# A change to a kernel

A Trainium2 kernel in Tile. Each change is traced through the code before it is run; then its result is given, and at the end why.

## The inputs

From the reference program:

~~~python
kernel_name = 'mk_gps_d2_gnn_r16_9b443a'
~~~

The reference program's inputs, by name, type and shape:

~~~text
x: float32 [625, 1024]
src: int32 [10000]
dst: int32 [10000]
L0_gnn_rms_w: float32 [1024]
L0_gnn_W_down: float32 [1024, 256]
L0_gnn_Wl: float32 [256, 256]
L0_gnn_Wr: float32 [256, 256]
L0_gnn_att: float32 [4, 64]
L0_gnn_W_up: float32 [256, 1024]
L0_mix_W_q: float32 [1024, 1024]
L0_mix_b_q: float32 [1024]
L0_mix_W_k: float32 [1024, 1024]
L0_mix_b_k: float32 [1024]
L0_mix_W_v: float32 [1024, 1024]
L0_mix_b_v: float32 [1024]
L0_mix_W_o: float32 [1024, 1024]
L0_mix_b_o: float32 [1024]
L0_ffn_w_gate: float32 [256, 1024]
L0_ffn_w_up: float32 [256, 1024]
L0_ffn_w_down: float32 [1024, 256]
L1_gnn_W_self0: float32 [1024, 1024]
L1_gnn_W_neigh0: float32 [1024, 1024]
L1_gnn_b0: float32 [1024]
L1_gnn_W_self1: float32 [1024, 1024]
L1_gnn_W_neigh1: float32 [1024, 1024]
L1_gnn_b1: float32 [1024]
L1_mix_Wq: float32 [1024, 1024]
L1_mix_bq: float32 [1024]
L1_mix_Wk: float32 [1024, 1024]
L1_mix_bk: float32 [1024]
L1_mix_Wv: float32 [1024, 1024]
L1_mix_bv: float32 [1024]
L1_mix_Wo: float32 [1024, 1024]
L1_mix_bo: float32 [1024]
L1_ffn_g1: float32 [1024]
L1_ffn_g2: float32 [1024]
L1_ffn_Wq: float32 [1024, 1024]
L1_ffn_Wkc: float32 [256, 1024]
L1_ffn_Wvc: float32 [256, 1024]
L1_ffn_Wo: float32 [1024, 1024]
L1_ffn_Wr: float32 [8, 1024]
L1_ffn_expert_bias: float32 [8]
L1_ffn_sW1: float32 [1024, 1024]
L1_ffn_sW2: float32 [1024, 1024]
L1_ffn_sW3: float32 [1024, 1024]
L1_ffn_eW1: float32 [8, 1024, 1024]
L1_ffn_eW2: float32 [8, 1024, 1024]
L1_ffn_eW3: float32 [8, 1024, 1024]
~~~

## The kernel

This version passes the check below. Parts that the changes do not touch are left out, as marked.

~~~python
from contextlib import ExitStack
import concourse.bass as bass
import concourse.tile as tile
from concourse import mybir
from concourse.masks import make_identity
from concourse._compat import with_exitstack
FP = mybir.dt.float32
BF = mybir.dt.bfloat16
HF = mybir.dt.float16
I32 = mybir.dt.int32
AF = mybir.ActivationFunctionType
ALU = mybir.AluOpType
# ... lines 13 to 16 left out
NT = 5
P = 125
NP = 626
HN = 313
# ... lines 21 to 23 left out
EF = E // 128
ER = E - EF * 128
D = 1024
KC = D // 128
NE = 8
NB = 17
# ... lines 30 to 34 left out
def gps_kernel(ctx: ExitStack, tc: tile.TileContext, w: dict, out: bass.AP):
    nc = tc.nc
    const = ctx.enter_context(tc.tile_pool(name="const", bufs=1))
    dram = ctx.enter_context(tc.tile_pool(name="dram", bufs=1, space=DRAM))
    psums = []
    def ps1(name):
        pool, n = psums[-1]
        return pool.tile([128, 512], FP, tag="ps1", name=name, bufs=n)
    def ps2(name):
        return psums[-1][0].tile([128, 2, 512], FP, tag="ps2", name=name, bufs=3)
    ident = const.tile([128, 128], FP, name="ident")
    make_identity(nc, ident)
# ... lines 47 to 54 left out
    turn = [0]
    def copy(dst, src):
        turn[0] ^= 1
        if turn[0]:
            nc.vector.tensor_copy(dst, src)
        else:
            nc.scalar.activation(dst, src, AF.Copy)
    def rows(pool, src, lo, n, tag, bufs=2):
# ... lines 63 to 75 left out
    def group(dst, pairs):
        for i, (lhsT, rhs) in enumerate(pairs):
            nc.tensor.matmul(dst, lhsT=lhsT, rhs=rhs, start=(i == 0), stop=(i == len(pairs) - 1))
    def feat(name, pairs):
        p = ps2(name)
        for h in range(2):
            group(p[:, h, :HN], [(a, b[:, h * HN:(h + 1) * HN]) for a, b in pairs])
# ... lines 83 to 85 left out
    def nodes(t):
        return slice(t * P, (t + 1) * P)
    def pad(T):
        nc.vector.memset(T[:, :, N:NP], 0.0)
    def transpose_in(T, t, src, finish=None):
        for h in range(2):
            p = ps1("ptr").rearrange("p (c n) -> p c n", c=4)
            for c in range(4):
                k = 4 * h + c
                nc.tensor.transpose(p[:, c, :P], src[:, k * 128:(k + 1) * 128], ident[:P, :P])
            dst = T[:, 4 * h:4 * h + 4, nodes(t)]
            if finish is None:
                copy(dst, p[:, :, :P])
            else:
                finish(dst, p[:, :, :P], h)
# ... lines 101 to 103 left out
    def norm_stats(pool):
# ... lines 105 to 112 left out
        nc.scalar.activation(rstd, mv[:, :, 1], AF.Sqrt, bias=eps_ln[:P], scale=1.0)
        nc.vector.reciprocal(rstd, rstd)
        return mv, rstd
    def normed(dst, t, stats):
        mv, rstd = stats
        nc.vector.tensor_scalar(dst, x[:, t, :], mv[:, t, 0:1], rstd[:, t:t + 1],
                                op0=ALU.subtract, op1=ALU.mult)
    def rms(dst, src, scratch):
        nc.scalar.activation(scratch, src, AF.Square, accum_out=dst)
        nc.scalar.activation(dst, dst, AF.Sqrt, bias=eps_6[:P], scale=1.0 / D)
# ... lines 123 to 127 left out
    class Stream:
        def __init__(self):
            self.open = []
        def __call__(self, prep=None, pe=None, after=None, after2=None):
            if prep is not None:
                prep()
            for steps in self.open:
                if steps:
                    steps.pop(0)()
# ... lines 137 to 140 left out
        def flush(self):
            while self.open:
                self()
                self.open = [steps for steps in self.open if steps]
    wpool = graph.enter_context(tc.tile_pool(name="w", bufs=6))
    big = graph.enter_context(tc.tile_pool(name="big", bufs=2))
    midp = graph.enter_context(tc.tile_pool(name="mid", bufs=4))
    mix = graph.enter_context(tc.tile_pool(name="mix", bufs=1))
# ... lines 149 to 152 left out
    do = Stream()
    hold = {}
    def mid(shape, name):
        return midp.tile(shape, FP, tag="mid", name=name)
    def bigT(name):
        return big.tile([128, KC, NP], FP, tag="big", name=name, padded_shape=[128, KC, 640])
    class LinearAttention:
        def __init__(self, xnT, names, bq, work, rows_on):
            self.xnT, self.names, self.work, self.rows_on = xnT, names, work, rows_on
# ... lines 162 to 168 left out
        def half(self, c):
# ... lines 170 to 172 left out
            self.kf = mid([P, NT, 512], "kf")
            self.v = mid([P, NT, 4, 129], "v")
            nc.gpsimd.memset(self.v[:, :, :, 128:129], 1.0)
            self.kv.append(mix.tile([128, 4, 256], FP, tag="kv", name="kv", bufs=2))
        def key(self, t):
            kf, bk, wk = self.kf, self.bk, self.wk
            def pe():
                hold["pk", t] = ps1("pk")
                group(hold["pk", t][:P], [(self.xnT[:, k, nodes(t)], wk(k)) for k in range(KC)])
            def after():
                kb = mix.tile([P, 512], FP, tag="kb", name="kb", bufs=1)
                nc.vector.tensor_tensor(kb, hold.pop(("pk", t))[:P], bk[:P], op=ALU.add)
                ke = mix.tile([P, 512], FP, tag="ke", name="ke", bufs=1)
                nc.scalar.activation(ke, kb, AF.Exp)
                nc.scalar.activation(kb, kb, AF.Relu)
                hold["k", t] = ke, kb
            def after2():
                ke, kb = hold.pop(("k", t))
                nc.vector.scalar_tensor_tensor(kf[:, t, :], ke, 1.0, kb, op0=ALU.min, op1=ALU.add)
            do(None, pe, after, after2)
            self.work(6.9)
        def value(self, t):
            v, bv, wv = self.v, self.bv, self.wv
            def pe():
                hold["pv", t] = ps1("pv")
                group(hold["pv", t][:P], [(self.xnT[:, k, nodes(t)], wv(k)) for k in range(KC)])
            def after():
                nc.vector.tensor_tensor(v[:, t, :, 0:128],
                                        hold.pop(("pv", t))[:P].rearrange("p (a b) -> p a b", a=4),
                                        bv[:P].rearrange("p (a b) -> p a b", a=4), op=ALU.add)
            do(None, pe, after)
            self.work(6.9)
        def states(self):
            kf, v, kv = self.kf, self.v, self.kv[-1]
            def state(a):
                def pe():
                    hold["pkv", a] = ps1("pkv")
                    group(hold["pkv", a][:, :129], [(kf[:, t, a * 128:(a + 1) * 128], v[:, t, a, :])
                                                    for t in range(NT)])
                def after():
                    pkv = hold.pop(("pkv", a))
# ... lines 214 to 217 left out
                do(None, pe, after)
                self.work(3.0)
            return [lambda a=a: state(a) for a in range(4)]
        def query(self, m):
# ... lines 222 to 224 left out
            def pe():
                hold["pq"] = feat("pq", [(wq(k, m % 4 * 128, 128), self.xnT[:, k, :]) for k in range(KC)])
# ... lines 227 to 234 left out
            do(None, pe, after)
            self.work(8.5)
        def answer(self, m, oT):
            kv, a = self.kv[m // 4], m % 4
            def pe():
                hold["pdo"] = [feat("pd", [(kv[:, a, 128:256], hold["qf", m])]),
                               feat("po", [(kv[:, a, 0:128], hold["qf", m])])]
            def after():
                pd, po = hold["pdo"]
                z = mix.tile([128, NP], FP, tag="qe", name="z", bufs=1)
                nc.vector.tensor_scalar(halves(z), pd, 1e-6, None, op0=ALU.add)
                nc.vector.reciprocal(z, z)
                nc.vector.tensor_tensor(halves(oT[:, m, :]), po, halves(z), op=ALU.mult)
            do(None, pe, after)
            self.work(3.5)
    with ExitStack() as st0:
# ... lines 251 to 255 left out
        xnT = bigT("xnT")
        with ExitStack() as edges:
# ... lines 258 to 270 left out
            wd = wpool.tile([128, KC, 256], FP, tag="w", name="wd")
            nc.sync.dma_start(out=wd, in_=w["W_down"].rearrange("(k p) n -> p k n", p=128))
            for t in range(1, NT):
                rows_dma(nc.sync, xin[:, t, :], xrows[t])
            wlr = wpool.tile([128, 2, 512], FP, tag="w", name="wlr")
            nc.sync.dma_start(out=wlr[:, :, 0:256], in_=w["gat_Wl"].rearrange("(k p) n -> p k n", p=128))
            nc.sync.dma_start(out=wlr[:, :, 256:512], in_=w["gat_Wr"].rearrange("(k p) n -> p k n", p=128))
# ... lines 278 to 295 left out
            at = pool.tile([128, EN], I32, name="at")
            nc.vector.scalar_tensor_tensor(at, df, float(N), sf, op0=ALU.mult, op1=ALU.add)
            pad(xnT)
            nc.vector.memset(xl1[:, :, :, 64:65], 1.0)
            rwb = rw.unsqueeze(2).to_broadcast([128, KC, 256])
            counting = iter([(lo, hi, t) for lo, hi in ((0, 27), (27, 53), (53, EN)) for t in range(lo, hi)])
            part = {}
            def count():
                lo, hi, t = next(counting, (0, 0, 0))
                if not hi:
                    return False
                def prep():
                    od = pool.tile([128, HN + 1], BF, tag="od", name="od", bufs=3)
                    nc.vector.tensor_scalar(od, places[:, 0:HN + 1], dm[:, t:t + 1], up[:, t:t + 1],
                                            op0=ALU.is_equal, op1=ALU.mult)
                    os = pool.tile([128, NP], BF, tag="os", name="os", bufs=3)
                    nc.vector.tensor_scalar(os, places, sf[:, t:t + 1], None, op0=ALU.is_equal)
                    part["od"], part["os"] = od, os
                def pe():
                    if t == lo:
                        part["pc"] = psums[-1][0].tile([128, NT, 512], FP, tag="pct", name="pct", bufs=1)
                    for j in range(NT):
                        nc.tensor.matmul(part["pc"][:P, j, :HN], lhsT=part["os"][:, nodes(j)],
                                         rhs=part["od"][:, :HN], start=(t == lo), stop=(t == hi - 1))
                def decode():
                    for j in range(0, NT, 2):
                        js = slice(j, min(j + 2, NT))
                        n = js.stop - j
                        low, high, v = CT[:, js, 0:HN], CT[:, js, HN:NP], part["pc"][:P, js, :HN]
                        u = pool.tile([P, 2, HN], FP, tag="u", name="u", bufs=1)[:, 0:n, :]
                        nc.vector.tensor_scalar(u, v, 1728.0, BIG, op0=ALU.subtract, op1=ALU.add)
                        nc.vector.tensor_scalar(u, u, BIG, None, op0=ALU.subtract)
                        if lo == 0:
                            nc.vector.tensor_tensor(low, v, u, op=ALU.subtract)
                            nc.vector.tensor_scalar(high, u, 1.0 / 4096, None, op0=ALU.mult)
                        else:
                            nc.vector.scalar_tensor_tensor(high, u, 1.0 / 4096, high, op0=ALU.mult, op1=ALU.add)
                            nc.vector.tensor_tensor(u, v, u, op=ALU.subtract)
                            nc.vector.tensor_tensor(low, low, u, op=ALU.add)
                    if hi == EN:
                        for s in range(NT):
                            nc.vector.tensor_tensor(CT[:, s, nodes(s)], CT[:, s, nodes(s)], ident[:P, :P],
                                                    op=ALU.add)
                do(prep, pe, decode if t == hi - 1 else None)
                return True
            xlr = mid([P, NT, 512], "xlr")
# ... lines 342 to 345 left out
            r0 = pool.tile([P, NT], FP, name="r0")
            def norm(t):
                st = pool.tile([P, 2, 6], FP, tag="st", name="st", bufs=2)
                for h in range(2):
                    nc.vector.bn_stats(st[:, h, :], xin[:, t, h * 512:(h + 1) * 512])
                nc.vector.bn_aggr(mv[:, t, :], st)
                rs = rstd[:, t:t + 1]
                nc.scalar.activation(rs, mv[:, t, 1:2], AF.Sqrt, bias=eps_ln[:P], scale=1.0)
                nc.vector.reciprocal(rs, rs)
                nc.vector.tensor_scalar(xin[:, t, :], xin[:, t, :], mv[:, t, 0:1], rs,
                                        op0=ALU.subtract, op1=ALU.mult)
            def turn_x(t):
                do(None, lambda: transpose_in(xnT, t, xin[:, t, :]))
            def down(t):
                def prep():
                    rr, rs = r0[:, t:t + 1], rstd[:, t:t + 1]
                    nc.vector.scalar_tensor_tensor(rr, mv[:, t, 1:2], rs, rs, op0=ALU.mult, op1=ALU.mult)
# ... lines 363 to 407 stand in the diff
            def score(dst, m, n, p):
                nc.vector.scalar_tensor_tensor(m, m, 0.2, m, op0=ALU.mult, op1=ALU.max)
                nc.vector.tensor_tensor(m, m, att[0:p].unsqueeze(1).to_broadcast([p, n, 256]), op=ALU.mult)
                nc.vector.tensor_reduce(dst, m.rearrange("p t (h e) -> p t h e", h=4), AX.X, ALU.add)
            es = pool.tile([128, EN, 4], FP, name="es")
            G = 2
            groups = [(lo, min(G, EF - lo), 128) for lo in range(0, EF, G)] + [(EF, 1, ER)]
            ab = {}
            def gather(g, j):
                lo, n, p = groups[g]
                if j == 0:
# ... lines 419 to 424 left out
            def score_group(g):
                lo, n, p = groups[g]
                a, b = ab.pop(g)
# ... lines 428 to 430 left out
            def scatter(g, j):
                lo, n, p = groups[g]
# ... lines 433 to 437 left out
            own = pool.tile([P, NT, 4], FP, name="own")
            def self_loops():
                for t in range(NT):
                    m = pool.tile([P, 1, 256], FP, tag="xd", name="gs", bufs=2)
                    nc.vector.tensor_tensor(m[:, 0, :], xlr[:, t, 0:256], xlr[:, t, 256:512], op=ALU.add)
                    score(own[:, t:t + 1, :], m, 1, P)
                    nc.vector.tensor_copy(xl1[:, t, :, 0:64],
                                          xlr[:, t, 0:256].rearrange("p (h e) -> p h e", h=4))
                diagonal = scores[0:N * (N + 1), :].rearrange("(d s) h -> d s h", s=N + 1)[:, 0, :]
                for t in range(NT):
                    rows_dma(nc.scalar, diagonal[nodes(t), :], own[:, t, :])
# ... lines 449 to 455 stand in the diff
                        self_loops()
                    if 1 <= g <= len(groups):
                        score_group(g - 1)
                    for j in range(G):
                        if g < len(groups):
                            gather(g, j)
                        if g >= 2:
                            scatter(g - 2, j)
            lin = LinearAttention(xnT, ("L0_Wq", "L0_Wk", "L0_bk", "L0_Wv", "L0_bv"), w["L0_bq"], work, nc.sync)
            work(0.0)
            states = []
            for c in range(2):
                lin.half(c)
                for t in range(NT):
                    for f in (lin.key, lin.value):
                        f(t)
                        for _ in range(6 if c == 0 else 0):
                            if count():
                                work(1.1)
                while count():
                    work(1.1)
# ... lines 477 to 480 left out
            do.flush()
            psA.close()
            psums.pop()
            psB = ctx.enter_context(tc.tile_pool(name="psB", bufs=1, space=PSUM, reuse_waits="tile"))
            psums.append((psB, 2))
            oT = bigT("oT")
            wo = []
            lin.query(0)
            for f in states[1]:
                f()
            for m in range(KC):
                if m + 1 < KC:
                    lin.query(m + 1)
                lin.answer(m, oT)
                if m == 3 or m == 7:
# ... lines 496 to 502 stand in the diff
        wu = wpool.tile([128, 2, D], FP, tag="w", name="wu")
        nc.sync.dma_start(out=wu, in_=w["W_up"].rearrange("(k p) n -> p k n", p=128))
        for t in range(NT):
            rows_dma(nc.sync, x[:, t, :], xrows[t])
        stage = big.tile([128, 5 * D], FP, tag="big", name="stage")
        stage3 = mid([128, 2, D], "stage3")
        for i, name in enumerate(("w_gate", "w_up")):
            nc.sync.dma_start(out=stage[:, i * 2 * D:(i + 1) * 2 * D].rearrange("p (k n) -> p k n", k=KC),
                              in_=w[name].rearrange("(k p) n -> p k n", p=128))
        nc.sync.dma_start(out=stage3, in_=w["w_down"].rearrange("(k p) n -> p k n", p=128))
        bo_t = stage[:, 4 * D:5 * D]
        nc.sync.dma_start(out=bo_t, in_=w["L0_bo"].to_broadcast([128, D]))
        gu = wpool.tile([128, KC, 512], BF, tag="w", name="gu", padded_shape=[128, KC, 512])
        dn = late.tile([128, 2, D], BF, name="dn")
        raw = [stage[:, 0:2 * D], stage[:, 2 * D:4 * D], stage3.rearrange("p k n -> p (k n)")]
        made = [gu[:, :, 0:256], gu[:, :, 256:512], dn]
        part3 = late.tile([128, 3], FP, name="part3")
        mean1 = late.tile([128, 128], FP, name="mean1")
        wmean = late.tile([128, 3], FP, name="wmean")
        wscale = late.tile([128, 3], FP, name="wscale")
# ... lines 523 to 526 left out
        def weight_means():
            def pe():
                hold["pm"] = ps1("pm")
                group(hold["pm"][:, 0:3], [(mean1, part3)])
# ... lines 531 to 533 left out
            do(None, pe, after)
        def ternary(i):
            v = raw[i]
            nc.vector.tensor_scalar(v, v, wscale[:, i:i + 1], 1.0, op0=ALU.mult, op1=ALU.min)
            nc.vector.tensor_scalar(v, v, -1.0, MAGIC, op0=ALU.max, op1=ALU.add)
            m = made[i]
            nc.vector.tensor_scalar(m, v.rearrange("p (k n) -> p k n", k=m.shape[1]), MAGIC, None,
                                    op0=ALU.subtract)
        def mixed(t):
            for c in range(2):
                def pe(c=c):
                    if c == 0:
                        hold["px", t] = ps2("px1")
                    for k in range(KC):
                        nc.tensor.matmul(hold["px", t][:P, c, :], lhsT=oT[:, k, nodes(t)], rhs=wo[c](k),
                                         start=(k == 0), stop=False)
                yield lambda pe=pe: do(None, pe)
        def load_scores(t):
            hold["sc", t] = mid([P, N, 4], "sc")
            rows_dma(nc.gpsimd, hold["sc", t].rearrange("p s h -> p (s h)"), sview[t])
        def exps(t):
            sc = hold["sc", t]
# ... lines 556 to 561 stand in the diff
            ex, pT = hold.pop(("sc", t)), mid([P, NT, 4, P], "pT")
            hold["pT", t] = pT
            for s in range(NT):
                def pe():
                    pp = hold["pp"] = ps1("pexT").rearrange("p (h n) -> p h n", h=4)
                    for h in range(4):
                        nc.tensor.transpose(pp[:P, h, :P], ex[:, nodes(s), h], ident[:P, :P])
                def after(s=s):
                    nc.vector.tensor_tensor(pT[:, s], hold["pp"][:P, :, :P],
                                            CT[:, s, nodes(t)].unsqueeze(1).to_broadcast([P, 4, P]),
                                            op=ALU.mult)
                do(None, pe, after)
        def sums(t):
            pT = hold.pop(("pT", t))
            def pe():
                pg4 = hold["pg"] = ps1("pg")[:, :260].rearrange("p (h e) -> p h e", h=4)
                for h in range(4):
                    group(pg4[:P, h, :], [(pT[:, s, h, :], xl1[:, s, h, :]) for s in range(NT)])
            def after():
                pg4 = hold["pg"]
                den = late.tile([P, 4], FP, tag="den", name="den", bufs=2)
                nc.vector.tensor_scalar(den, pg4[:P, :, 64], 1e-16, None, op0=ALU.add)
                nc.vector.reciprocal(den, den)
                go = hold["go"] = late.tile([P, 4, 64], FP, tag="go", name="go", bufs=1)
                nc.vector.tensor_tensor(go, pg4[:P, :, 0:64],
                                        den.unsqueeze(2).to_broadcast([P, 4, 64]), op=ALU.mult)
            do(None, pe, after)
        def turn_sums(t):
            def pe():
                pt = hold["pt"] = ps1("pgoT").rearrange("p (c n) -> p c n", c=4)
                go = hold["go"].rearrange("p h e -> p (h e)")
                for c in range(2):
                    nc.tensor.transpose(pt[:, c, :P], go[:, c * 128:(c + 1) * 128], ident[:P, :P])
            def after():
                nc.scalar.activation(goT[:, :, nodes(t)], hold["pt"][:, 0:2, :P], AF.Copy)
            do(None, pe, after)
        def up_again(t):
            px = hold.pop(("px", t))
            def pe():
                for c in range(2):
                    for k in range(2):
                        nc.tensor.matmul(px[:P, c, :], lhsT=goT[:, k, nodes(t)],
# ... lines 604 to 607 left out
            do(None, pe, after)
        mv0 = late.tile([P, NT, 2], FP, name="mv0")
        rs0 = late.tile([P, NT], FP, name="rs0")
        mv1 = mix.tile([P, NT, 2], FP, name="mv1")
        rs1 = mix.tile([P, NT], FP, name="rs1")
        rx = late.tile([P, NT], FP, name="rx")
        rh = late.tile([P, NT], FP, name="rh")
        def stats(t, mv, rstd):
            st = late.tile([P, 2, 6], FP, tag="st", name="st", bufs=2)
            for h in range(2):
                nc.vector.bn_stats(st[:, h, :], x[:, t, h * 512:(h + 1) * 512])
            nc.vector.bn_aggr(mv[:, t, :], st)
            nc.scalar.activation(rstd[:, t:t + 1], mv[:, t, 1:2], AF.Sqrt, bias=eps_ln[:P], scale=1.0)
            nc.vector.reciprocal(rstd[:, t:t + 1], rstd[:, t:t + 1])
        def quantise(dst, src, r):
            nc.vector.tensor_reduce(r, src, AX.X, ALU.max, apply_absolute_value=True)
            nc.vector.tensor_scalar(r, r, 1e-5, 1.0 / 127.0, op0=ALU.max, op1=ALU.mult)
            sx = late.tile([P, 1], FP, tag="sx", name="sx", bufs=2)
# ... lines 626 to 643 stand in the diff
                        for c in range(4):
                            k = 4 * h + c
# ... lines 646 to 652 stand in the diff
                    group(hold["pgu"][:P], [(qT[:, k, 0:P], gu[:, k, :]) for k in range(KC)])
                def after():
# ... lines 655 to 662 stand in the diff
            def f3():
                def pe():
                    hold["ph"] = ps1("phT").rearrange("p (c n) -> p c n", c=4)
                    for c in range(2):
                        nc.tensor.transpose(hold["ph"][:, c, :P], sg[:, c * 128:(c + 1) * 128], ident[:P, :P])
                def after():
                    nc.vector.tensor_scalar(hT[:, :, 0:P], hold["ph"][:, 0:2, :P], MAGIC, None, op0=ALU.subtract)
                do(None, pe, after)
            def f4():
                def pe():
                    hold["pdn"] = [ps1("pdn") for c in range(2)]
                    for c in range(2):
                        group(hold["pdn"][c][:P], [(hT[:, k, 0:P], dn[:, k, c * 512:(c + 1) * 512])
                                                   for k in range(2)])
                def after():
                    rd = late.tile([P, 1], FP, tag="rd", name="rd", bufs=2)
                    nc.vector.tensor_scalar(rd, wmean[:P, 2:3], rh[:, t:t + 1], None, op0=ALU.mult)
                    for c in range(2):
# ... lines 681 to 748 stand in the diff
        ones = pool.tile([P, P], FP, name="ones")
        nc.vector.memset(ones, 1.0)
        dinv = pool.tile([P, NP], FP, name="dinv")
        b0_t = pool.tile([128, KC], FP, name="b0_t")
        nc.gpsimd.dma_start(out=b0_t, in_=w["b0"])
        b1_t = rows(pool, w["b1"], 0, D, "b1_t", bufs=1)
        bo_t = rows(pool, w["L1_bo"], 0, D, "bo1_t", bufs=1)
        nc.gpsimd.tensor_tensor(b1_t, b1_t, bo_t, op=ALU.add)
        def degrees():
            for t in range(NT):
                nc.vector.tensor_tensor(CT[:, t, nodes(t)], CT[:, t, nodes(t)], ident[:P, :P], op=ALU.subtract)
            def pe():
                pdeg = hold["pdeg"] = ps2("pdeg")
                for h in range(2):
                    group(pdeg[:P, h, :HN], [(ones, CT[:, s, h * HN:(h + 1) * HN]) for s in range(NT)])
# ... lines 764 to 766 left out
            do(None, pe, after)
        states = [lin1.states()]
        lin1.half(1)
        lin1.key(0)
        for f in states[0]:
            f()
        lin1.value(0)
        degrees()
        for t in range(1, NT):
            lin1.key(t)
            lin1.value(t)
# ... lines 778 to 780 left out
        lin1.query(0)
        for f in lin1.states():
            f()
        xnh = []
        for m in range(KC):
            if m + 1 < KC:
                lin1.query(m + 1)
            lin1.answer(m, oT)
            if m < 2:
                xh = mid([P, NT, 512], "xnh")
                for t in range(NT):
                    nc.vector.tensor_scalar(xh[:, t, :], x[:, t, m * 512:(m + 1) * 512], mv1[:, t, 0:1],
                                            rs1[:, t:t + 1], op0=ALU.subtract, op1=ALU.mult)
# ... lines 794 to 797 left out
        for k in range(KC):
            if k % 4 == 0:
                meanT.append(mid([128, 4, NP], "meanT"))
# ... lines 801 to 805 left out
            do(None, pe, after)
        hT = []
        for m in range(KC):
            if m % 4 == 0:
                ws, wn = Half(wpool, w["W_self0"], m // 4), Half(wpool, w["W_neigh0"], m // 4)
                hT.append(mid([128, 4, NP], "hT"))
            a = m % 4
            def pe():
                hold["ph"] = feat("ph", [(ws(k, a * 128, 128), xnT1[:, k, :]) for k in range(KC)]
                                  + [(wn(k, a * 128, 128), meanT[k // 4][:, k % 4, :]) for k in range(KC)])
            def after(m=m):
                nc.scalar.activation(halves(hT[m // 4][:, m % 4, :]), hold["ph"], AF.Relu, bias=b0_t[:, m:m + 1])
            do(None, pe, after)
        z = big.tile([P, NT, D], FP, tag="big", name="z")
        for c in range(2):
            wn1 = Half(wpool, w["W_neigh1"], c)
            for t in range(NT):
                def pe():
                    hold["pz"] = ps1("pz")
                    group(hold["pz"][:P], [(hT[k // 4][:, k % 4, nodes(t)], wn1(k)) for k in range(KC)])
                def after(t=t, c=c):
                    copy(z[:, t, c * 512:(c + 1) * 512], hold["pz"][:P])
                do(None, pe, after)
        ws = [Half(wpool, w["W_self1"], c) for c in range(2)]
        wo = [Half(wpool, w["L1_Wo"], 0), Half(midp, w["L1_Wo"], 1, tag="mid", padded=[128, 4, 645])]
        for t in range(NT):
            for c in range(2):
                def pe():
                    hold["px"] = ps1("px3")
                    group(hold["px"][:P], [(hT[k // 4][:, k % 4, nodes(t)], ws[c](k)) for k in range(KC)]
                          + [(oT[:, k, nodes(t)], wo[c](k)) for k in range(KC)]
                          + [(CT[:, s, nodes(t)], z[:, s, c * 512:(c + 1) * 512]) for s in range(NT)])
# ... lines 838 to 840 left out
                do(None, pe, after)
        do.flush()
    hand.close()
    graph.close()
    wpool = ctx.enter_context(tc.tile_pool(name="moew", bufs=7))
# ... lines 846 to 861 left out
    def rms_T(T, X, r, which, store=None):
        pad(T)
        for t in range(NT):
# ... lines 865 to 868 left out
            if store is not None:
                nc.scalar.dma_start(out=store[nodes(t), :], in_=xs)
            transpose_in(T, t, xs, lambda dst, src, h: by_gain(dst, src, which, h, P))
    stats = norm_stats(pool)
    X = big.tile([P, NT, D], FP, tag="big", name="X")
    for t in range(NT):
        normed(X[:, t, :], t, stats)
# ... lines 876 to 887 left out
    for t in range(NT):
        pv = ps1("pvc")
        group(pv[:P, :256], [(nxT[:, k, nodes(t)], wvc[:, k, :]) for k in range(KC)])
        copy(vc[:, t, :], pv[:P, :256])
    aT = bigT("aT")
    for c in range(2):
        wq = Half(wpool, w["Wq"], c)
        for hh in range(2):
# ... lines 896 to 902 left out
            for t in range(NT):
                psc = ps2("psc").rearrange("p h n -> p (h n)")
                for lo, hi in ((0, 512), (512, N)):
                    group(psc[:P, lo:hi], [(qT[:, a, nodes(t)], kcT[:, a, lo:hi]) for a in range(2)])
# ... lines 907 to 911 left out
                nc.scalar.activation(pr, psc[:P, :N], AF.Exp, bias=mx, scale=1.0 / 16.0, accum_out=den)
# ... lines 913 to 915 left out
                for s in range(NT):
                    nc.tensor.transpose(pp[:P, s, :P], pr[:, nodes(s)], ident[:P, :P])
                copy(pT[:, :, nodes(t)], pp[:P, 0:NT, :P])
# ... lines 919 to 921 left out
    for c in range(2):
        wo = Half(wpool, w["Wo"], c)
        for t in range(NT):
            pp = ps1("pX2")
            group(pp[:P], [(aT[:, k, nodes(t)], wo(k)) for k in range(KC)])
# ... lines 927 to 944 left out
    for t in range(NT):
        pl = ps1("plg")
        group(pl[:P, :NE], [(tT[:, k, nodes(t)], wr[:, k, :]) for k in range(KC)])
        nc.vector.tensor_tensor(lg[:, t, :], pl[:P, :NE], eb_t, op=ALU.add)
# ... lines 949 to 954 left out
    nc.vector.tensor_tensor(lg, lg, wide(m0), op=ALU.subtract)
# ... lines 956 to 963 left out
    for i in range(2):
# ... lines 965 to 969 left out
        first = small(f"first{i}")
        nc.vector.tensor_reduce(first, hot, AX.X, ALU.min)
        nc.vector.tensor_tensor(hot, num, wide(first), op=ALU.is_equal)
# ... lines 973 to 976 left out
    e2, p1 = small("e2"), small("p1")
    nc.vector.tensor_tensor(e2, best[1], best[0], op=ALU.subtract)
    nc.scalar.activation(e2, e2, AF.Exp)
    nc.vector.tensor_scalar(p1, e2, 1.0, None, op0=ALU.add)
    nc.vector.reciprocal(p1, p1)
    nc.vector.tensor_tensor(e2, e2, p1, op=ALU.mult)
    before = pool.tile([P, P], FP, name="before")
# ... lines 984 to 990 left out
    prank = ps1("prank")
    flat = both.rearrange("p t e -> p (t e)")
    group(prank[:P, 0:NT * NE], [(before, flat)])
    rank = pool.tile([P, NT + 1, NE], FP, name="rank")
    nc.vector.tensor_copy(rank[:, 0:NT, :], prank[:P, 0:NT * NE].rearrange("p (t e) -> p t e", t=NT))
    ptot = ps1("ptot")
    group(ptot[:P, 0:NT * NE], [(ones, flat)])
# ... lines 998 to 1011 left out
    nc.vector.tensor_tensor(first_blk, ends[3], ends[0], op=ALU.subtract)
# ... lines 1013 to 1040 left out
    slots = pool.tile([128, NB], I32, name="slots")
# ... lines 1042 to 1051 left out
    count = nc.values_load(meta[0:1, NB:NB + 1], min_val=0, max_val=NB,
                           skip_runtime_bounds_check_because="a sum of eight clamped counts of blocks")
    hT = pool.tile([128, KC, NP], FP, name="hT")
    for c in range(2):
        w1, w3 = Half(wpool, w["sW1"], c), Half(wpool, w["sW3"], c)
        for a in range(4):
            p1_ = feat("p1", [(w1(k, a * 128, 128), tT[:, k, :]) for k in range(KC)])
            p3_ = feat("p3", [(w3(k, a * 128, 128), tT[:, k, :]) for k in range(KC)])
            sg = pool.tile([128, 2, HN], FP, tag="su", name="sg", bufs=2)
            nc.scalar.activation(sg, p1_, AF.Sigmoid)
            nc.vector.tensor_tensor(sg, p1_, sg, op=ALU.mult)
            nc.vector.tensor_tensor(halves(hT[:, 4 * c + a, :]), p3_, sg, op=ALU.mult)
    def block(b):
# ... lines 1065 to 1071 left out
        for h in range(2):
            p = ps1("pxg").rearrange("p (c n) -> p c n", c=4)
            for c in range(4):
                k = 4 * h + c
                nc.tensor.transpose(p[:, c, :], xg[:, k * 128:(k + 1) * 128], ident)
            by_gain(xgT[:, 4 * h:4 * h + 4, :], p, 1, h, 128)
        hb = pool.tile([128, KC, 128], FP, tag="hb", name="hb", bufs=2)
        for c in range(2):
            w1, w3 = Half(wpool, W1, c), Half(wpool, W3, c)
            pu = ps2("pu")
            group(pu[:, 0, :], [(xgT[:, k, :], w1(k)) for k in range(KC)])
            group(pu[:, 1, :], [(xgT[:, k, :], w3(k)) for k in range(KC)])
            su = pool.tile([128, 512], FP, tag="su", name="su", bufs=2, padded_shape=[128, 2 * HN])
            nc.scalar.activation(su, pu[:, 0, :], AF.Sigmoid)
            nc.vector.tensor_tensor(su, pu[:, 0, :], su, op=ALU.mult)
            nc.vector.tensor_tensor(su, pu[:, 1, :], su, op=ALU.mult)
            p = ps1("phb").rearrange("p (c n) -> p c n", c=4)
            for a in range(4):
                nc.tensor.transpose(p[:, a, :], su[:, a * 128:(a + 1) * 128], ident)
            copy(hb[:, 4 * c:4 * c + 4, :], p)
        yb = pool.tile([128, D], FP, tag="yb", name="yb", bufs=2)
        py = ps2("pyb")
        for c in range(2):
            w2 = Half(wpool2, W2, c)
            group(py[:, c, :], [(hb[:, k, :], w2(k)) for k in range(KC)])
# ... lines 1097 to 1107 left out
    def rest(b):
        with tc.If(count > b):
# ... lines 1110 to 1113 left out
    with tc.manual_schedule(engines={mybir.EngineType.PE, mybir.EngineType.DVE, mybir.EngineType.Pool}):
# ... lines 1115 to 1122 left out
        def shared(t):
            for c in range(2):
                pp = ps1("py")
                group(pp[:P], [(hT[:, k, nodes(t)], sw2[k // 5][:, k % 5, c * 512:(c + 1) * 512])
# ... lines 1127 to 1129 left out
        def routed(t, pair):
            for yg, weight in zip(pair, (p1, e2)):
# ... lines 1132 to 1134 left out
        for t in range(NT):
# ... lines 1136 to 1143 left out
            rows_dma(nc.sync, out[nodes(t), :], x[:, t, :])
# ... lines 1145 to 1218 left out
~~~

## The check

Each version is built for the chip and then run in the instruction-level simulator with its race detector on. The run must end, and the outputs must be finite and agree with the reference within bounds. A version can fail by a data race, a semaphore race, a deadlock, NaN or inf, wrong values, a read of memory that it has not written, or a refusal by the build. The simulator fills memory that was never written with NaN and refuses most reads of bytes that still belong to an earlier tile. Tile gives a tile its slot at its first write; tiles of one tag take their slots in the order in which the code first writes them, while other ready work may be reordered; a deadlock over slots is found when the kernel is built.

## Change 1, to the kernel above

~~~diff
--- before.py
+++ after.py
@@ -363,45 +363,52 @@
                     nc.scalar.activation(rr, rr, AF.Sqrt, bias=eps_6[:P], scale=1.0)
                     nc.vector.reciprocal(rr, rr)
                 def pe():
-                    hold["pd"] = ps1("pxd")
-                    group(hold["pd"][:P, :256], [(xnT[:, k, nodes(t)], wd[:, k, :]) for k in range(KC)])
+                    hold["pd", t] = ps1("pxd")
+                    group(hold["pd", t][:P, :256], [(xnT[:, k, nodes(t)], wd[:, k, :]) for k in range(KC)])
                 def after():
-                    hold["xd"] = pool.tile([P, 256], FP, tag="xd", name="xd", bufs=2)
-                    nc.vector.tensor_scalar(hold["xd"], hold["pd"][:P, :256], r0[:, t:t + 1], None, op0=ALU.mult)
+                    hold["xd", t] = pool.tile([P, 256], FP, tag="xd", name="xd", bufs=2)
+                    nc.vector.tensor_scalar(hold["xd", t], hold.pop(("pd", t))[:P, :256], r0[:, t:t + 1], None,
+                                            op0=ALU.mult)
                 do(prep, pe, after)
             def turn_down(t):
                 def pe():
-                    hold["pt"] = ps1("pxdT").rearrange("p (c n) -> p c n", c=4)
+                    pt = hold["pt", t] = ps1("pxdT").rearrange("p (c n) -> p c n", c=4)
                     for c in range(2):
-                        nc.tensor.transpose(hold["pt"][:, c, :P], hold["xd"][:, c * 128:(c + 1) * 128],
-                                            ident[:P, :P])
+                        nc.tensor.transpose(pt[:, c, :P], hold["xd", t][:, c * 128:(c + 1) * 128], ident[:P, :P])
                 def after():
-                    hold["xdT"] = pool.tile([128, 2, P], FP, tag="xdT", name="xdT", bufs=2)
-                    nc.vector.tensor_copy(hold["xdT"], hold["pt"][:, 0:2, :P])
+                    hold["xdT", t] = pool.tile([128, 2, P], FP, tag="xdT", name="xdT", bufs=2)
+                    nc.vector.tensor_copy(hold["xdT", t], hold.pop(("pt", t))[:, 0:2, :P])
                 do(None, pe, after)
             def left_right(t):
                 def pe():
-                    hold["pl"] = ps1("plr")
-                    group(hold["pl"][:P], [(hold["xdT"][:, k, :], wlr[:, k, :]) for k in range(2)])
+                    hold["pl", t] = ps1("plr")
+                    group(hold["pl", t][:P], [(hold["xdT", t][:, k, :], wlr[:, k, :]) for k in range(2)])
                 def after():
-                    nc.scalar.activation(xlr[:, t, :], hold["pl"][:P], AF.Copy)
+                    nc.scalar.activation(xlr[:, t, :], hold.pop(("pl", t))[:P], AF.Copy)
                     rows_dma(nc.scalar, xl_d.rearrange("(t p) e -> t p e", p=P)[t], xlr[:, t, 0:256])
                     rows_dma(nc.scalar, xr_d.rearrange("(t p) e -> t p e", p=P)[t], xlr[:, t, 256:512])
                 do(None, pe, after)
-            for _ in range(4):
-                count()
+            norm(0)
+            count()
+            count()
+            turn_x(0)
             nc.vector.tensor_tensor(wd, wd, rwb, op=ALU.mult)
-            norm(0)
+            norm(1)
+            count()
+            turn_x(1)
             for t in range(NT):
-                turn_x(t)
-                count()
-                if t + 1 < NT:
-                    norm(t + 1)
+                if t + 2 < NT:
+                    norm(t + 2)
                 down(t)
-                count()
+                if t + 2 < NT:
+                    turn_x(t + 2)
+                else:
+                    count()
+                if t:
+                    left_right(t - 1)
                 turn_down(t)
-                count()
-                left_right(t)
+            count()
+            left_right(NT - 1)
             do.flush()
             nc.sync.dma_start(out=scores.rearrange("(p a b) h -> p a (b h)", p=128, a=28),
                               in_=far.unsqueeze(1).to_broadcast([128, 28, 440]))
@@ -449,7 +456,7 @@
             beat = dict(us=0.0, g=0)
             def work(us):
                 beat["us"] += us
-                while beat["us"] >= 7.0 * beat["g"] and beat["g"] < len(groups) + 2:
+                while beat["us"] >= 8.0 * beat["g"] and beat["g"] < len(groups) + 2:
                     g = beat["g"]
                     beat["g"] += 1
                     if g == 1:
@@ -496,7 +503,7 @@
                     wo.append(Half(wpool, w["L0_Wo"], m // 4))
             do.flush()
             while beat["g"] < len(groups) + 2:
-                work(7.0)
+                work(8.0)
         xpool = ctx.enter_context(tc.tile_pool(name="xpool", bufs=1, side="right", reuse_waits="tile"))
         x = xpool.tile([P, NT, D], FP, name="x")
         late = st0.enter_context(tc.tile_pool(name="l0r", bufs=1, reuse_waits="tile"))
@@ -556,6 +563,7 @@
             mx = late.tile([P, 4], FP, tag="mx", name="mx", bufs=2)
             nc.vector.tensor_reduce(mx, sc.rearrange("p s h -> p h s"), AX.X, ALU.max)
             nc.vector.tensor_scalar(mx, mx, -1.0, None, op0=ALU.mult)
+            yield
             for h in range(4):
                 nc.scalar.activation(sc[:, :, h], sc[:, :, h], AF.Exp, bias=mx[:, h:h + 1], scale=1.0)
         def turn_exps(t):
@@ -626,18 +634,17 @@
             nc.vector.reciprocal(sx, r)
             nc.vector.tensor_scalar(dst, src, sx, MAGIC, op0=ALU.mult, op1=ALU.add)
         def ffn(t):
-            room = mid([128, 2560], "room")
+            room = late.tile([128, 1536], FP, tag="room", name="room", bufs=1)
             xq = room[:P, 0:D]
             qT = room[:, D:D + KC * 64].bitcast(BF).rearrange("p (k n) -> p k n", k=KC)
-            sg = room[:P, 1536:1792]
-            hT = room[:, 1792:1920].bitcast(BF).rearrange("p (k n) -> p k n", k=2)
-            unmagic = late.tile([128, 1], FP, tag="unmagic", name="unmagic", bufs=1)
+            sg = room[:P, 0:256]
+            hT = room[:, 256:384].bitcast(BF).rearrange("p (k n) -> p k n", k=2)
+            def p1():
+                stats(t, mv0, rs0)
+                nc.vector.tensor_scalar(xq, x[:, t, :], mv0[:, t, 0:1], rs0[:, t:t + 1],
+                                        op0=ALU.subtract, op1=ALU.mult)
+                quantise(xq, xq, rx[:, t:t + 1])
             def f1():
-                def prep():
-                    stats(t, mv0, rs0)
-                    nc.vector.tensor_scalar(xq, x[:, t, :], mv0[:, t, 0:1], rs0[:, t:t + 1],
-                                            op0=ALU.subtract, op1=ALU.mult)
-                    quantise(xq, xq, rx[:, t:t + 1])
                 def pe():
                     for h in range(2):
                         p = ps1("ptr").rearrange("p (c n) -> p c n", c=4)
@@ -646,7 +653,7 @@
                             nc.tensor.transpose(p[:, c, :P], xq[:, k * 128:(k + 1) * 128], ident[:P, :P])
                         nc.vector.tensor_scalar(qT[:, 4 * h:4 * h + 4, 0:P], p[:, :, :P], MAGIC, None,
                                                 op0=ALU.subtract)
-                do(prep, pe)
+                do(None, pe)
             def f2():
                 def pe():
                     hold["pgu"] = ps1("pgu")
@@ -655,8 +662,10 @@
                     pgu = hold["pgu"]
                     rgu = late.tile([P, 2], FP, tag="rgu", name="rgu", bufs=2)
                     nc.vector.tensor_scalar(rgu, wmean[:P, 0:2], rx[:, t:t + 1], None, op0=ALU.mult)
-                    nc.scalar.activation(sg, pgu[:P, 0:256], AF.Sigmoid, scale=rgu[:, 0:1])
-                    nc.vector.scalar_tensor_tensor(sg, pgu[:P, 0:256], rgu[:, 0:1], sg, op0=ALU.mult, op1=ALU.mult)
+                    nc.vector.tensor_scalar(rgu[:, 0:1], rgu[:, 0:1], 0.5, None, op0=ALU.mult)
+                    nc.scalar.activation(sg, pgu[:P, 0:256], AF.Tanh, scale=rgu[:, 0:1])
+                    nc.vector.scalar_tensor_tensor(sg, sg, 1.0, pgu[:P, 0:256], op0=ALU.add, op1=ALU.mult)
+                    nc.vector.tensor_tensor(rgu[:, 1:2], rgu[:, 0:1], rgu[:, 1:2], op=ALU.mult)
                     nc.vector.scalar_tensor_tensor(sg, pgu[:P, 256:512], rgu[:, 1:2], sg, op0=ALU.mult, op1=ALU.mult)
                     quantise(sg, sg, rh[:, t:t + 1])
                 do(None, pe, after)
@@ -681,68 +690,80 @@
                         xc = x[:, t, c * 512:(c + 1) * 512]
                         nc.vector.scalar_tensor_tensor(xc, hold["pdn"][c][:P], rd, xc, op0=ALU.mult, op1=ALU.add)
                 do(None, pe, after)
-            def turn():
-                def prep():
-                    stats(t, mv1, rs1)
-                    nc.vector.tensor_scalar(xq, x[:, t, :], mv1[:, t, 0:1], rs1[:, t:t + 1],
-                                            op0=ALU.subtract, op1=ALU.mult)
-                do(prep, lambda: transpose_in(xnT1, t, xq))
-            return [f1, f2, f3, f4, turn]
+            def p5():
+                stats(t, mv1, rs1)
+                nc.vector.tensor_scalar(xq, x[:, t, :], mv1[:, t, 0:1], rs1[:, t:t + 1],
+                                        op0=ALU.subtract, op1=ALU.mult)
+            def f5():
+                do(None, lambda: transpose_in(xnT1, t, xq))
+            return p1, f1, f2, f3, f4, p5, f5
         for t in range(NT):
             nc.gpsimd.tensor_tensor(x[:, t, :], x[:, t, :], bo_t[:P], op=ALU.add)
         weight_sums()
-        for f in mixed(0):
-            f()
+        first_mixed = list(mixed(0))
+        first_mixed[0]()
         weight_means()
         load_scores(0)
         load_scores(1)
-        exps(0)
+        first_mixed[1]()
+        for i in range(3):
+            ternary(i)
+        for _ in exps(0):
+            pass
         for f in mixed(1):
             f()
-        for i in range(3):
-            ternary(i)
         xnT1 = bigT("xnT1")
         nc.gpsimd.memset(xnT1[:, :, N:NP], 0.0)
         lin1 = LinearAttention(xnT1, ("L1_Wq", "L1_Wk", "L1_bk", "L1_Wv", "L1_bv"), w["L1_bq"],
                                lambda us: None, nc.gpsimd)
-        first = []
-        for p in range(NT + 1):
+        kv_pieces = iter([(f, t) for t in range(NT) for f in ("key", "value")])
+        made_of = {}
+        def spacer(p, c):
+            if p + 2 < NT:
+                if c == 0:
+                    made_of["mixed"] = list(mixed(p + 2))
+                made_of["mixed"][c]()
+            else:
+                f, t = next(kv_pieces)
+                getattr(lin1, f)(t)
+        for p in range(NT + 2):
             if p < NT:
                 turn_exps(p)
-                if p + 1 < NT:
-                    exps(p + 1)
-            else:
-                for f in first[4:6]:
-                    f()
-            pieces = iter(ffn(p - 1) if p else [])
-            step = lambda: [f() for f in [next(pieces, None)] if f]
-            step()
-            if p < NT:
-                sums(p)
-            more = list(mixed(p + 2)) if p + 2 < NT else []
-            if p == 3:
+            do()
+            if p == NT - 2:
                 lin1.half(0)
-                first = [f for t in range(NT) for f in (lambda t=t: lin1.key(t), lambda t=t: lin1.value(t))]
-            if p >= 3:
-                more = first[2 * (p - 3):2 * (p - 3) + 2] if p < NT else first[6:8]
-            for f in more[0:1]:
-                f()
-            step()
+            if p >= 2:
+                made_of[p - 2][5]()
+            ex = exps(p + 1) if p + 1 < NT else iter(())
+            next(ex, None)
+            spacer(p, 0)
+            if p >= 2:
+                made_of[p - 2][6]()
+            if 1 <= p <= NT:
+                made_of[p - 1] = ffn(p - 1)
+                made_of[p - 1][0]()
+            next(ex, None)
             if p + 2 < NT:
                 load_scores(p + 2)
             if p < NT:
+                sums(p)
+            if 1 <= p <= NT:
+                made_of[p - 1][1]()
+                do()
+                made_of[p - 1][2]()
+            if p <= NT:
+                spacer(p, 1)
+            if p < NT:
                 turn_sums(p)
-            for f in more[1:2]:
-                f()
-            step()
+            if 1 <= p <= NT:
+                made_of[p - 1][3]()
             do()
             if p < NT:
                 up_again(p)
-            step()
-            do()
-            step()
-        for f in first[8:10]:
-            f()
+            if 1 <= p <= NT:
+                made_of[p - 1][4]()
+        for f, t in kv_pieces:
+            getattr(lin1, f)(t)
         do.flush()
     with ExitStack() as st2:
         pool = st2.enter_context(tc.tile_pool(name="l1", bufs=1, reuse_waits="tile"))
~~~

### Trace

1. Hunks in order.
- 363: `hold` entries keyed by `t`; prologue reordered (`norm`, `turn_x` two tiles ahead, `left_right(t - 1)`, fewer `count()` calls, `wd` scaling after `turn_x(0)`); tags `ps1`, `xd`, `xdT` (bufs=2).
- 449, 496: `work` pace 7.0 to 8.0; gather, scatter, `self_loops` placement.
- 556: `exps` becomes a generator; `mx`, `sc`.
- 626: `room` moves from tag `mid` to `late`, `[128, 1536]`, bufs=1; `sg` at columns 0:256, `hT` at 256:384, both inside `xq`; `unmagic` removed; `p1` split out.
- 646: `do(None, pe)`.
- 655: Sigmoid replaced by Tanh; `rgu` rescaled.
- 681: `p5`, `f5` split; main loop rewritten over `range(NT + 2)`; tags `mid`, `ps1`, `ps2`, `w`, `big`, `room`.

2. `Stream`. Lines 137 to 140 are left out. The old `turn_down` read `hold["xd"]` directly after `down` plus one `count()`, and the printed part runs pending steps after `prep`; so one call runs `prep`, one pending step per open list, then presumably `pe`. The trace takes an `after` as run by the next `do`.

3. Prologue. Does `down(t)` precede the write of `xnT` tile t? `turn_x(0)`, `turn_x(1)` come before the loop; trip t issues `turn_x(t + 2)` for t=0,1,2. Every tile 0..4 is normed and transposed before its `down`. `down(0).after` runs in `turn_x(2)`, so `hold["xd", 0]` exists at `turn_down(0)`. `turn_down(0).after` runs in `down(1)`, before `left_right(0)`. Last trip: `turn_down(4)`, `count()` runs its `after`, `left_right(4)`, `do.flush()`. `nc.vector.tensor_tensor(wd, wd, rwb...)` still precedes `down(0)`. `xd` t is read in trip t and `xdT` t in trip t+1 before `xdT` t+1 is written: two slots suffice. Each `ps1` tile is emptied by the next call. The remaining edges are drained by `while count()`.

4. Pace. `while beat["g"] < len(groups) + 2: work(8.0)` advances `us` by the same 8.0 as the threshold, so every group is still gathered, scored and scattered before `load_scores`.

5. `exps`. `exps(0)` is exhausted by its `for`. In the loop the first `next(ex, None)` writes `mx`, the second runs the four Exp and stops. Both occur in trip p, before `turn_exps(p + 1)`. The `after` in `turn_exps` reads `hold["pp"]` before the next `pe` replaces it; the added `do()` finishes s=4.

6. Arithmetic. With g, u the PSUM halves and r0, r1 the scales, the old result is g·r0·sigmoid(g·r0)·u·r1. New: `rgu[:, 0:1]` = r0/2; `sg` = tanh(g·r0/2); `(sg + 1) * g`; `rgu[:, 1:2]` = r0·r1/2; product u·(r0·r1/2)·(tanh+1)·g. Since sigmoid(y) = (1+tanh(y/2))/2, the two agree. Each VectorE instruction has at most one PSUM tensor input, as the Trainium skill, PSUM — Partial Sum Buffer, requires. `unmagic` has no printed reader.

7. Aliasing in `room`. Order for tile t: `p1` writes `xq` 0:1024; `f1` transposes it into `qT` 1024:1536; `f2.after` writes `sg` after those reads; `f3.after` writes `hT` on 128 partitions, bf16 `[128, 2, 128]`, columns 0:125, exactly what `f4` reads; `p5` overwrites `xq` in trip t+2, after `f4.pe` of trip t+1. All in one tile, so the accesses are dependency-tracked. `f2.after` runs in `spacer(p, 1)`, before `f3`; `f3.after` in the `do()` before `f4`.

8. One slot for `room`. Trip p: `[6]` of tile p-2 (`f5`, last reader of the old room, its `pe` issued in that call) precedes `ffn(p - 1)` and `p1`, the first write of the new room. `p5(p-2)` needs `f4(p-2).after`, run by the first `do` of trip p. `p1(p-1)` needs `up_again(p-1).after`, run in `f4` of trip p-1 or `turn_exps(1)`. Closed by program order.

9. Key and value against `xnT1`. `f5(t)` runs in trip t+2. Spacers: trip 3 key 0, value 0 (tile 0 from trip 2); trip 4 key 1, value 1 (trip 3); trip 5 key 2, value 2 (trip 4); trip 6 `spacer(6, 0)` key 3 (trip 5), then `f5(4)`; the tail does value 3, key 4, value 4. Ten pieces, none reads an unwritten tile. `lin1.half(0)` at p=3 precedes the first. `kb` (bufs=1): key 0's `after2` runs two calls later, long before key 1.

10. `ps2`, bufs=3. `px` 0 and 1 before the loop; `px` 2 in trip 0; `up_again(0)` ends trip 0 and its `after` runs at the start of trip 1, before `spacer(1, 0)` writes `px` 3. At most three live. `made_of["mixed"][1]` completes each pair before `up_again`.

11. `ps1`, two slots. Trip 2: `f5(0)` copies both halves inside `pe`. `sums` writes `pg`; its `after` runs at the head of `f1`, before `ptr` is taken twice. `pgu` is freed in `spacer(p, 1)`, `pt` in `f3`, `ph` in `do()`. `f4` takes both slots for `pdn`, with `up_again` using only `px`; their `after` runs before the next `pexT`. In trip 3, `pv` from `spacer(3, 1)` is freed in `turn_sums`. No request waits on a reader issued later.

12. `mid`, four slots. Before the loop: `stage3` (last read by `ternary(2)`), `sc` 0, `sc` 1, possibly a `Half` weight. Trip 0: `pT` 0, then `sc` 2 after `sc` 0 is consumed. Trip 2: `pT` 2, `sc` 3, `sc` 4. Trip 3: `pT` 3, `sc` 4, `kf`, `v`: four, with `sc` 3 consumed in `turn_exps(3)`; `v` is first written by the memset in `half`, `kf` in key 0's `after2`. Trip 4: `sc` 4, `kf`, `v`, `pT` 4: four, `pT` 3 released by `sums(3)`. With `room` gone from the tag, the demand is one lower than the old loop's in these trips. `half`'s weight loads (lines 170 to 172) are left out; `wo` is last read in `spacer(2, 1)`, before p=3.

13. `big`, two slots: `oT`, `stage`. `xnT1`'s memset follows the `gpsimd` adds reading `bo_t` and the `ternary` reads of `stage`, all issued earlier, so the slot frees. `ternary` needs `wscale`: `weight_means().after` runs in `first_mixed[1]()`, the call just before. `weight_sums` (lines 523 to 526) is left out.

14. Space. `late` gains 1536 × 4 = 6144 bytes per partition and loses the small `unmagic` slot. `mid` stays sized by its largest tile (`room` was 10240 bytes; `[128, 4, 645]` is 10320). The Trainium skill, SBUF — State Buffer, gives about 208 KiB usable per partition. `w` 6 × 8192, `big` 2 × 20480, `mid` 4 × about 10320, `x` 20480 give about 148 KiB; the rest of `mix`, `late`, `const` and `CT` is partly left out, so the total cannot be formed.

15. Weighing. No printed line yields a certain fault. The open risk is the 6144-byte growth of step 14, then a slot cycle through unseen `Half` loads. The riskiest new access is the write of the single `room` slot in `p1`, closed by `made_of[p - 2][6]()` standing before `made_of[p - 1] = ffn(p - 1)`. The forecast is a pass.

Verdict before the run: it passes the check (chance of passing: 72 in 100).

### Result

The version passed the check. It also gave the right result on a Trainium2 chip.

## Why change 1 passed

A near version deadlocked:

~~~text
DeadlockException: Deadlock detected!
Tile room_3378 (needed by I-3386, InstTensorScalarPtr from kernel.py::644) is waiting for a slot of tag 'mid' of pool 'mid' (bufs=4); all of that tag's slots are held by pT_3320, room_3189, sc_3231, v_3368.
Tile ptr_3419 (needed by I-3420, InstMatmult from kernel.py::95) is waiting for a slot of tag 'ps1' of pool 'psB' (bufs=2); all of that tag's slots are held by pk_3399, ptr_3413.
If the tiles on a line above must be live at the same time, raise bufs= for their tag or give some of them another tag.
  line 1234, in kernel: with tile.TileContext(nc) as tc:
~~~

From that version to this one:

~~~diff
--- before.py
+++ after.py
@@ -564,4 +564,5 @@
             nc.vector.tensor_reduce(mx, sc.rearrange("p s h -> p h s"), AX.X, ALU.max)
             nc.vector.tensor_scalar(mx, mx, -1.0, None, op0=ALU.mult)
+            yield
             for h in range(4):
                 nc.scalar.activation(sc[:, :, h], sc[:, :, h], AF.Exp, bias=mx[:, h:h + 1], scale=1.0)
@@ -634,10 +635,9 @@
             nc.vector.tensor_scalar(dst, src, sx, MAGIC, op0=ALU.mult, op1=ALU.add)
         def ffn(t):
-            room = mid([128, 2560], "room")
+            room = late.tile([128, 1536], FP, tag="room", name="room", bufs=1)
             xq = room[:P, 0:D]
             qT = room[:, D:D + KC * 64].bitcast(BF).rearrange("p (k n) -> p k n", k=KC)
-            sg = room[:P, 1536:1792]
-            hT = room[:, 1792:1920].bitcast(BF).rearrange("p (k n) -> p k n", k=2)
-            unmagic = late.tile([128, 1], FP, tag="unmagic", name="unmagic", bufs=1)
+            sg = room[:P, 0:256]
+            hT = room[:, 256:384].bitcast(BF).rearrange("p (k n) -> p k n", k=2)
             def p1():
                 stats(t, mv0, rs0)
@@ -709,5 +709,6 @@
         for i in range(3):
             ternary(i)
-        exps(0)
+        for _ in exps(0):
+            pass
         for f in mixed(1):
             f()
@@ -734,12 +735,13 @@
             if p >= 2:
                 made_of[p - 2][5]()
+            ex = exps(p + 1) if p + 1 < NT else iter(())
+            next(ex, None)
+            spacer(p, 0)
+            if p >= 2:
+                made_of[p - 2][6]()
             if 1 <= p <= NT:
                 made_of[p - 1] = ffn(p - 1)
                 made_of[p - 1][0]()
-            if p + 1 < NT:
-                exps(p + 1)
-            spacer(p, 0)
-            if p >= 2:
-                made_of[p - 2][6]()
+            next(ex, None)
             if p + 2 < NT:
                 load_scores(p + 2)
~~~

The tightest place is tag `mid` (bufs=4) in trip p=3, where `lin1.half(0)` adds `v` and `kf`. Rule: a tile takes its slot at its first write, as the check says, and keeps it until its last access, read or write, is done.

The near version kept `room = mid([128, 2560], "room")` and ran `made_of[p - 1][0]()` before `made_of[p - 2][6]()`. The ids fit trip 3: `room_3189` (tile 1), `sc_3231` (4), `pT_3320` (3) and `v_3368` fill four slots, and `room_3378` asks for a fifth. The old room is released only by the transposes of `f5`, written later. The second, `ptr_3419`, waits for a `ps1` slot held by `pk_3399` and `ptr_3413`, whose readers likely sit behind the blocked I-3386. The build gave no program.

The original kernel also had `room` in `mid`, but its last `step()` ran `turn` in the same trip, so one room was live.

Two lines hold this version. `late.tile([128, 1536], FP, tag="room", name="room", bufs=1)` leaves `pT`, `sc`, `v`, `kf` in `mid`: four of four. `made_of[p - 2][6]()` now precedes `ffn(p - 1)`, so the single slot's last reader is written before its next first write. Either line alone: not run.

The trace in hindsight. One clause of step 12 is false; the other steps hold. Steps 8 and 12 decided it: `f5` of tile p-2 before `p1` of tile p-1, and four `mid` tiles in trips 3 and 4. Step 11 did not trace `pk` beside `ptr` in trip 3, the pair in the near version's message; key 0's `after` runs in the `f5` call ahead of its `pe`. Step 2 guessed the left-out part of `Stream`; steps 12, 13 and 14 rested on left-out `half`, `Half`, `weight_sums` and pool contents, and step 12's "one lower" is false: the old loop also held four `mid` tiles in these trips (`room`, `sc` 4, `v`, `kf` in trip 3; `sc` 4, `pT` 4, `v`, `kf` in trip 4). The pass settles the 6144-byte growth of `late` and the slot cycle through unseen weight loads.

To carry over. When a loop is skewed so that one tile's last step moves into the next trip, count the live tiles of each tag in the trip where long-lived tiles join, and check that the old tile's last access is written before the new tile's first write.
